# A change to a kernel

A Trainium2 kernel in raw Bass. Each change is traced through the code before it is run; then its result is given, and at the end why.

## The inputs

From the reference program:

~~~python
kernel_name = 'mk_decoder_preln_d2_seqx_r8_99a5a8'
~~~

The reference program's inputs, by name, type and shape:

~~~text
x: float32 [4, 256, 256]
ctx_2048: float32 [4, 256, 256]
itok_BxS_13_99985: int32 [4, 256]
L0_attn_Wqkv: float32 [256, 768]
L0_attn_Wo: float32 [256, 256]
L0_ffn_Wg: float32 [16, 256]
L0_ffn_W1: float32 [16, 176, 256]
L0_ffn_W3: float32 [16, 176, 256]
L0_ffn_W2: float32 [16, 256, 176]
L0_ffn_Ws1: float32 [352, 256]
L0_ffn_Ws3: float32 [352, 256]
L0_ffn_Ws2: float32 [256, 352]
L1_attn_w_qkv: float32 [768, 256]
L1_attn_w_proj: float32 [256, 256]
L1_ffn_w_gate: float32 [1024, 256]
L1_ffn_w_up: float32 [1024, 256]
L1_ffn_w_down: float32 [256, 1024]
L1_ffn_ln_weight: float32 [1024]
~~~

## The kernel

This version passes the check below. Parts that the changes do not touch are left out, as marked.

~~~python
from contextlib import ExitStack
import numpy as np
import concourse.bass as bass
from concourse import mybir
ALU = mybir.AluOpType
ACT = mybir.ActivationFunctionType
AX = mybir.AxisListType
F32 = mybir.dt.float32
F16 = mybir.dt.float16
BF16 = mybir.dt.bfloat16
I32 = mybir.dt.int32
U32 = mybir.dt.uint32
RADD = bass.bass_isa.ReduceOp.add
RMAX = bass.bass_isa.ReduceOp.max
P = 128
B, S, D = 4, 256, 256
T = B * S
KT = D // P
JT = S // P
H, HD = 16, 16
G4 = H // 4
QKV = 3 * D
INTER, E0 = 176, 16
SHARED = 2 * INTER
MOE_ROWS = E0 * INTER + SHARED
MOE_TILES = -(-MOE_ROWS // P)
MOE_PAD = MOE_TILES * P
E1, F1 = 4, 256
HASH_TILES = E1 * F1 // P
VOCAB = 12500
INNER = 1024
LN_EPS, RMS_EPS = 1e-5, 1e-6
ROUND = 12582912.0
# ... lines 34 to 36 left out
MASKED = -1e30
MAX_BANKS = (2, 4, 0)
W_COLS = KT * MOE_PAD
W_SLICE = W_COLS // B
TERN = 2048
C_ID, C_QK, C_KQ, C_COS, C_SIN, C_SELH, C_PAD = 0, P, 2 * P, 3 * P, 3 * P + 32, 3 * P + 64, 3 * P + 80
C_COLS = C_PAD + 12
# ... lines 44 to 59 left out
def selections():
    sel0 = np.zeros((33, MOE_PAD), np.float16)
    for e in range(E0):
        sel0[e, e * INTER:(e + 1) * INTER] = 1
        sel0[16 + e, e * INTER:(e + 1) * INTER] = 1
    sel0[32, E0 * INTER:MOE_ROWS] = 1
    sel1 = np.zeros((E1, E1 * F1), np.float16)
    for e in range(E1):
        sel1[e, e * F1:(e + 1) * F1] = 1
    return sel0, sel1
class Signal:
    def __init__(self, sem, per):
        self.sem, self.per = sem, per
    def at(self, turn, k):
        return turn * self.per + k
def decoder(nc, x, tok, w0, wg, ctxT, w1, w3, w2, tern, lnw, const, ident16, sel0, sel1, out):
    ctx = ExitStack()
    with ctx:
        cursor = [-(-nc.sbuf_base // 32) * 32]
        def sb(name, shape, dt, at=None):
            size = int(np.prod(shape[1:])) * {F32: 4, F16: 2, BF16: 2, I32: 4}[dt]
            if at is None:
                at = cursor[0]
                cursor[0] += -(-size // 32) * 32
            t = nc.alloc_sbuf_tensor_at(name, shape, dt, offset=at)
            assert at + size <= nc.sbuf_usable_end, (name, at + size)
            return t
        def sig(name, per=1):
            return Signal(ctx.enter_context(nc.semaphore(name)), per)
# ... lines 89 to 94 left out
        selh = sb("selh", [P, H, P], BF16)
        half = sb("half", [P, 11], F32)
        wt_at = cursor[0]
        w0h = sb("w0h", [P, 2080], F16)
# ... lines 99 to 125 left out
        st = sb("st", [P, JT, 6], F32)
        mv = sb("mv", [P, JT, 2], F32)
        ve = sb("ve", [P, JT], F32)
        rstd = sb("rstd", [P, JT], F32)
        y = sb("y", [P, JT, D], F32)
        yr = sb("yr", [P, JT, D], F32)
# ... lines 132 to 214 left out
        ff = sb("ff", [P, 2, INNER], F32, at=w_at + 47424)
        fyT = sb("fyT", [P, 2, KT, S], F16, at=w_at + 45376)
        ps = ctx.enter_context(nc.psum_tensor("ps", [P, 8, 512], F32))
        def bank16(n, dt=F16):
            return ps[:, n, :].bitcast(dt)
        ident = cst[:, C_ID:C_ID + P]
        d_x = sig("d_x")
        d_rest = sig("d_rest")
        d_c = sig("d_c")
        d_wqkv = sig("d_wqkv")
        d_w0 = sig("d_w0")
        d_ctx = sig("d_ctx")
        d_sel = sig("d_sel")
        d_wst = sig("d_wst", 48)
        d_abs = [sig("d_abs0", 16), sig("d_abs1", 16)]
        d_sel0 = sig("d_sel0")
        d_ts = [sig("d_ts0", 16), sig("d_ts1", 16)]
        d_lnw = sig("d_lnw")
        d_out = sig("d_out", 16)
        k_pool = sig("k_pool")
        k_dve = sig("k_dve")
        w0_hi = sig("w0_hi")
        w0_lo = sig("w0_lo")
        c_amax = sig("c_amax")
        c_all = sig("c_all")
        c_done = sig("c_done")
        c_hi = sig("c_hi")
        c_lo = sig("c_lo")
        t_ok = sig("t_ok")
        t_T = sig("t_T")
        stats = sig("stats")
        moments = sig("moments")
        veps = sig("veps")
        rstd_ok = sig("rstd_ok")
        y_ok = sig("y_ok")
        x_ok = sig("x_ok")
        fT = sig("fT")
        f_hi = sig("f_hi")
        f_lo = sig("f_lo")
        qkv_ok = sig("qkv_ok", 2)
        rope_ok = sig("rope_ok", 2)
        qk_hi = sig("qk_hi", 2)
        v_ok = sig("v_ok", 2)
        qk_st = sig("qk_st", 2)
        st_T = sig("st_T", 4)
        st_a = sig("st_a", 2)
        st_d = sig("st_d", 2)
        s_max = sig("s_max", 6)
        mx_ok = sig("mx_ok", 12)
        m_hi = sig("m_hi")
        m_lo = sig("m_lo")
        m_T = sig("m_T")
        m_ok = sig("m_ok")
        s_exp = sig("s_exp", 6)
        p_ok = sig("p_ok", 12)
        av_ok = sig("av_ok", 4)
        oT_ok = sig("oT_ok", 4)
        oo_ps = sig("oo_ps", 4)
        o_ok = sig("o_ok", 4)
        att_ok = sig("att_ok")
        v_step = sig("v_step")
        q_ok = sig("q_ok")
        q_T = sig("q_T")
        q_ev = sig("q_ev")
        xa_ok = sig("xa_ok")
        lg_ok = sig("lg_ok")
        lg_d = sig("lg_d")
        ctk_ok = sig("ctk_ok")
        lg_ex = sig("lg_ex")
        cw_T = sig("cw_T")
        cw_ok = sig("cw_ok")
        wst_hi = sig("wst_hi", 3)
        wst_lo = sig("wst_lo", 3)
        abs_ok = sig("abs_ok")
        p_step = sig("p_step")
        tern_q = sig("tern_q")
        tern_ok = sig("tern_ok")
        e_a = sig("e_a")
        e_b = sig("e_b")
        e_c = sig("e_c")
        e_sil = sig("e_sil")
        e_hb = sig("e_hb")
        e_hc = sig("e_hc")
        e_hi = sig("e_hi")
        e_lo = sig("e_lo")
        e_dn = sig("e_dn")
        f_gu = sig("f_gu", 2)
        f_sil = sig("f_sil", 2)
        f_h = sig("f_h", 2)
        f_w = sig("f_w", 2)
        f_sq = sig("f_sq")
        f_p = sig("f_p")
        f_q = sig("f_q")
        f_qT = sig("f_qT")
        f_ev = sig("f_ev")
        f_dn = sig("f_dn")
        f_add = sig("f_add")
        block = ctx.enter_context(nc.Block())
        x_v = x.rearrange("b (j p) d -> p b j d", p=P)
        out_v = out.rearrange("b (j p) d -> p b j d", p=P)
        xb = xs[:, :, :].rearrange("p (b j) d -> p b j d", b=B)
        def head(it):
            b = it % B
            return (b if b < 2 else 3 * b - 3) if it < B else 3 * B + (2 * b - 1 if b else 0)
        def context(b):
            return 3 * b + 2 if b < B - 1 else 3 * B - 2
        def router(b):
            return 3 * b + 4 if b < B - 2 else 2 * b + B + 1
        def tail(b):
            return 3 * B + (2 * b + 2 if b < B - 1 else 2 * B - 1)
        def q_head(b):
            return B + (2 * b - 1 if b else 0)
        def q_output(b):
            return B + (2 * b + 2 if b < B - 1 else 2 * B - 1)
        @block.sync
        def _(sp):
            sp.dma_start(xb[:, 0:1], x_v[:, 0:1]).then_inc(d_x.sem, 16)
            sp.dma_start(cst[:, :], const).then_inc(d_c.sem, 16)
            sp.dma_start(w0s[:, 0:KT * QKV], w0[:, 0:KT * QKV]).then_inc(d_wqkv.sem, 16)
            sp.dma_start(id16[:, :], ident16).then_inc(d_c.sem, 16)
            sp.dma_start(xb[:, 1:B], x_v[:, 1:B]).then_inc(d_rest.sem, 16)
            sp.dma_start(w0s[:, KT * QKV:2048], w0[:, KT * QKV:2048]).then_inc(d_w0.sem, 16)
            sp.dma_start(w0s[:, 2048:2080], wg).then_inc(d_w0.sem, 16)
            sp.dma_start(cs[:, :, :, :], ctxT).then_inc(d_ctx.sem, 16)
            sp.dma_start(sel1s[:, :], sel1).then_inc(d_sel.sem, 16)
            sp.dma_start(tki[:, :], tok).then_inc(d_sel.sem, 16)
            sp.wait_ge(w0_lo.sem, 2)
            def load_slices(b):
                for n, w in enumerate((w1, w3, w2)):
                    sp.dma_start(stage[:, n, :], w[:, bass.ds(b * W_SLICE, W_SLICE)]).then_inc(d_wst.sem, 16)
            load_slices(0)
            with sp.Fori(1, B) as b:
                sp.wait_ge(wst_lo.sem, b * 3)
                load_slices(b)
            sp.wait_ge(av_ok.sem, av_ok.at(B - 2, 4))
            sp.dma_start(sel0s[:, :], sel0).then_inc(d_sel0.sem, 16)
            sp.wait_ge(wst_lo.sem, 3 * B)
            for n in range(4):
                if n >= 2:
                    sp.wait_ge(abs_ok.sem, n - 1)
                sp.dma_start(tstage[:, n % 2, :], tern[:, n * TERN:(n + 1) * TERN]).then_inc(d_abs[n % 2].sem, 16)
            for n in range(4):
                sp.wait_ge(abs_ok.sem, n + 3 if n < 2 else 4)
                if n >= 2:
                    sp.wait_ge(tern_q.sem, n - 1)
                sp.dma_start(tstage[:, n % 2, :], tern[:, n * TERN:(n + 1) * TERN]).then_inc(d_ts[n % 2].sem, 16)
            sp.wait_ge(x_ok.sem, 2 * B + 2)
            sp.dma_start(lnwb[:, :], lnw[None, :].to_broadcast([P, INNER])).then_inc(d_lnw.sem, 16)
            with sp.Fori(0, B) as b:
                sp.wait_ge(f_add.sem, 2 * b + 2)
                sp.dma_start(out_v[:, bass.ds(b, 1)], xb[:, bass.ds(b, 1)]).then_inc(d_out.sem, 16)
            sp.wait_ge(d_out.sem, 16 * B)
        @block.gpsimd
        def _(g):
            def rsqrt_ln(ln):
                g.wait_ge(moments.sem, ln + 1)
                g.tensor_tensor(ve[:, :], mv[:, :, 1], half[:, 8:10], ALU.add).then_inc(veps.sem, 1)
                g.wait_ge(veps.sem, ln + 1)
                g.tensor_tensor(rstd[:, :], ve[:, :], half[:, 0:2], ALU.pow).then_inc(rstd_ok.sem, 1)
            def split_lo(b, n):
                g.wait_ge(wst_hi.sem, wst_hi.at(b, n + 1))
                g.tensor_tensor(wl[n][:, bass.ds(b * W_SLICE, W_SLICE)], stage[:, n, :],
                                wh[n][:, bass.ds(b * W_SLICE, W_SLICE)], ALU.subtract).then_inc(wst_lo.sem, 1)
            g.memset(half[:, 0:2], -0.5)
            g.memset(half[:, 2:8], -1.0)
            g.memset(half[:, 8:10], LN_EPS)
            g.memset(half[:, 10:11], RMS_EPS)
            for vt in vts:
                g.memset(vt[:, :, :, :], 0.0)
            g.memset(qst[:, :, :, 48:64], 0.0)
            g.memset(kst[:, :, :, 48:64], 0.0)
            g.memset(zero16[:, :], 0.0)
            g.memset(mtok[:, :, :, :], 0.0)
            g.memset(ctk[:, :, :], 1.0).then_inc(k_pool.sem, 1)
            g.wait_ge(k_pool.sem, 1)
            for vt in vts:
                g.memset(vt[:, :, :, HD:HD + 1], 1.0).then_inc(k_pool.sem, 1)
            rsqrt_ln(head(0))
            g.wait_ge(c_amax.sem, 1)
            g.partition_all_reduce(cam2[:, :], cam[:, :], P, RMAX).then_inc(c_all.sem, 1)
            g.wait_ge(d_ctx.sem, 16)
            g.tensor_scalar(ch[:, :, :, :], cs[:, :, :, :], 1.0, None, ALU.mult).then_inc(c_hi.sem, 1)
            g.wait_ge(c_hi.sem, 1)
            g.tensor_tensor(cl[:, :, :, :], cs[:, :, :, :], ch[:, :, :, :], ALU.subtract).then_inc(c_lo.sem, 1)
            rsqrt_ln(head(1))
            for b in range(B):
                if b:
                    rsqrt_ln(router(b - 1))
                split_lo(b, 0)
                split_lo(b, 1)
                rsqrt_ln(context(b))
                if b < B - 2:
                    rsqrt_ln(head(b + 2))
                split_lo(b, 2)
            rsqrt_ln(router(B - 1))
            n = 0
            g.wait_ge(abs_ok.sem, B)
            g.wait_ge(cw_ok.sem, B + 1)
            g.partition_all_reduce(aall[:, :], asum[:, :], P, RADD).then_inc(p_step.sem, 1)
            g.wait_ge(p_step.sem, 1)
            g.tensor_tensor(wsc[:, 2:5], aall[:, 2:8:2], aall[:, 3:8:2], ALU.add).then_inc(p_step.sem, 1)
            g.wait_ge(p_step.sem, 2)
            g.tensor_scalar(wms[:, 2:5], wsc[:, 2:5], 1.0 / (INNER * D), 1e-5, ALU.mult, ALU.max)
            g.tensor_scalar(wms[:, 0:1], aall[:, 0:1], 1.0 / (QKV * D), 1e-5, ALU.mult, ALU.max)
            g.tensor_scalar(wms[:, 1:2], aall[:, 1:2], 1.0 / (D * D), 1e-5, ALU.mult, ALU.max).then_inc(p_step.sem, 1)
            g.wait_ge(p_step.sem, 3)
            g.tensor_tensor(winv[:, :], wms[:, :], half[:, 2:7], ALU.pow).then_inc(p_step.sem, 1)
            g.wait_ge(p_step.sem, 4)
            rsqrt_ln(head(B))
            step = 4
            for n in range(4):
                g.wait_ge(d_ts[n % 2].sem, 16 * (n // 2 + 1))
                parts = [(0, QKV * KT, 0), (QKV * KT, TERN, 1)] if n == 0 else [(0, TERN, n + 1)]
                w = tstage[:, n % 2, :]
                for a, z, k in parts:
                    g.tensor_scalar(w[:, a:z], w[:, a:z], winv[:, k:k + 1], ROUND, ALU.mult, ALU.add).then_inc(p_step.sem, 1)
                step += len(parts)
                g.wait_ge(p_step.sem, step)
                g.tensor_scalar(w, w, ROUND - 1.0, ROUND + 1.0, ALU.max, ALU.min).then_inc(p_step.sem, 1)
                step += 1
                g.wait_ge(p_step.sem, step)
                g.tensor_scalar(wt[:, n, :], w, -ROUND, None, ALU.add).then_inc(tern_q.sem, 1)
            rsqrt_ln(head(B + 1))
            for b in range(B):
                rsqrt_ln(tail(b))
                if b < B - 2:
                    rsqrt_ln(head(B + b + 2))
            rsqrt_ln(5 * B)
            g.wait_ge(d_lnw.sem, 16)
            for t in range(2 * B):
                b, j = divmod(t, 2)
                if j == 0 and b < B - 1:
                    rsqrt_ln(5 * B + b + 1)
                if t >= 2:
                    g.wait_ge(f_q.sem, t - 1)
                for c in range(2):
                    g.wait_ge(f_h.sem, f_h.at(t, c + 1))
                    g.tensor_tensor(fw[:, j, c * 512:(c + 1) * 512], fh[:, j, c * 512:(c + 1) * 512],
                                    lnwb[:, c * 512:(c + 1) * 512], ALU.mult).then_inc(f_w.sem, 1)
                g.wait_ge(f_sq.sem, t + 1)
                g.tensor_tensor(sse[:, j:j + 1], ssq[:, j:j + 1], half[:, 10:11], ALU.add).then_inc(p_step.sem, 1)
                g.wait_ge(p_step.sem, step + t + 1)
                g.tensor_tensor(rms[:, j:j + 1], sse[:, j:j + 1], half[:, 0:1], ALU.pow).then_inc(f_p.sem, 1)
        @block.tensor
        def _(pe):
            def turn32(src, ready, value, bank=7):
                pe.wait_ge(ready, value)
                for kt in range(KT):
                    for j in range(JT):
                        mm = pe.transpose(ps[:, bank, kt * S + j * P:kt * S + (j + 1) * P],
                                          src[:, j, kt * P:(kt + 1) * P], ident)
                mm.then_inc(fT.sem, 1)
            def turn16(turn):
                pe.wait_ge(q_ok.sem, turn + 1)
                for kt in range(KT):
                    for j in range(JT):
                        mm = pe.transpose(bank16(7)[:, kt * S + j * P:kt * S + (j + 1) * P],
                                          qq[:, j, kt * P:(kt + 1) * P], id16[:, :])
                mm.then_inc(q_T.sem, 1)
            def three(out_ap, lh, ll, rh, rl):
                terms = [(lh, rh), (lh, rl), (ll, rh)]
                for n, (a, c) in enumerate(terms):
                    for kt in range(KT):
                        mm = pe.matmul(out_ap, a(kt), c(kt), start=(n == 0 and kt == 0), stop=(n == 2 and kt == KT - 1))
                return mm
            def unit(n):
                first = 8 * (n // 3)
                return ([first + 2 * i for i in range(4)], P) if n % 3 == 0 else \
                       ([first + 4 * (n % 3 - 1) + 2 * i for i in range(2)], S)
            def stack(it, u):
                if u == 0:
                    pe.wait_ge(qk_st.sem, qk_st.at(it, 2))
                    pe.wait_ge(v_ok.sem, v_ok.at(it, 2))
                if u == 2:
                    pe.wait_ge(st_a.sem, st_a.at(it, 1))
                if u == 3:
                    pe.wait_ge(st_d.sem, st_d.at(it, 1))
                src = (qst, kst)[u % 2]
                for pair in range(4):
                    for j in range(JT):
                        h = 8 * (u // 2) + 2 * pair
                        mm = pe.transpose(bank16(6 + u % 2)[:, pair * S + j * P:pair * S + (j + 1) * P],
                                          src[:, j, h:h + 2, :].rearrange("p h c -> p (h c)"), id16[:, :])
                mm.then_inc(st_T.sem, 1)
            def scores_max(it, n):
                qT, kT = qTs[it % 2], kTs[it % 2]
                if n % 3 == 0:
                    pe.wait_ge(st_a.sem, st_a.at(it, n // 3 + 1))
                    pe.wait_ge(st_d.sem, st_d.at(it, n // 3 + 1))
                if n >= 3:
                    pe.wait_ge(mx_ok.sem, mx_ok.at(it, 2 * (n - 3) + 2))
                elif n < 2 and it % B:
                    pe.wait_ge(p_ok.sem, p_ok.at(it - 1, 10 + 2 * n))
                elif n == 2 and it % B:
                    pe.wait_ge(o_ok.sem, o_ok.at(it - 1, 4))
                tiles, width = unit(n)
                qt = 0 if n % 3 == 0 else 1
                for par in range(2):
                    bank = ps[:, MAX_BANKS[n % 3] + par, :].rearrange("p (h k) -> p h k", k=width)
                    pe.matmul(bank[:, :, width - P:width], idb[:, :], mask_qk[:, 0:len(tiles), :],
                              start=True, stop=False, skip_group_check=True)
                for i, h in enumerate(tiles):
                    for par in range(2):
                        r = 64 * par
                        mm = pe.matmul(ps[:, MAX_BANKS[n % 3] + par, i * width:(i + 1) * width],
                                       qT[r:r + 48, h // 2, qt * P:(qt + 1) * P], kT[r:r + 48, h // 2, 0:width],
                                       start=False, stop=True, skip_group_check=True)
                mm.then_inc(s_max.sem, 1)
            def maxima_turned(it):
                pe.wait_ge(m_lo.sem, m_lo.at(it, 1))
                for j in range(JT):
                    mm = pe.transpose(bank16(0, BF16)[:, j * P:(j + 1) * P],
                                      mtok[:, j, :, :].rearrange("p a c -> p (a c)"), idb[:, :])
                mm.then_inc(m_T.sem, 1)
            def scores_exp(it, n):
                qT, kT = qTs[it % 2], kTs[it % 2]
                if n == 0:
                    pe.wait_ge(m_ok.sem, m_ok.at(it, 1))
                if n >= 2:
                    pe.wait_ge(p_ok.sem, p_ok.at(it, 2 * (n - 2) + 2))
                tiles, width = unit(n)
# ... lines 536 to 567 left out
            def back(it, grp):
                pe.wait_ge(oT_ok.sem, oT_ok.at(it, grp + 1))
                if grp:
                    pe.wait_ge(o_ok.sem, o_ok.at(it, grp))
                for j in range(JT):
                    mm = pe.transpose(ps[:, 1, j * P:(j + 1) * P], oTs[:, grp % 2, j * P:(j + 1) * P], ident)
                mm.then_inc(oo_ps.sem, 1)
            def first_turn(it):
                if it < B:
                    turn32(y, y_ok.sem, head(it) + 1)
                else:
                    turn16(q_head(it - B))
# ... lines 580 to 595 left out
            def router_turned(b):
                pe.wait_ge(ctk_ok.sem, b + 1)
                if b < B - 2:
                    pe.wait_ge(st_a.sem, st_a.at(b + 2, 2))
                for j in range(JT):
                    mm = pe.transpose(bank16(6)[:, j * P:(j + 1) * P], ctk[:, j, :], id16[:, :])
                mm.then_inc(cw_T.sem, 1)
            def router_norm_turned(b):
                turn32(yr, y_ok.sem, router(b) + 1, bank=0)
            def logits(b):
                pe.wait_ge(f_lo.sem, router(b) + 1)
                for j in range(JT):
                    t = b * S + j * P
                    mm = three(ps[:, 1, j * E0:(j + 1) * E0], lambda kt: yah[:, kt, t:t + P], lambda kt: yal[:, kt, t:t + P],
                               lambda kt: WG(w0h, kt), lambda kt: WG(w0l, kt))
                mm.then_inc(lg_ok.sem, 1)
# ... lines 612 to 653 left out
            def next_scores(it, more, ns):
                for n in ns:
                    if more:
                        scores_max(it + 1, n)
# ... lines 658 to 701 left out
                def inner(p, par, read):
                    products(p, par, read)
                    spread(p, par)
                def products(p, par, read):
                    if read is not None:
                        pe.wait_ge(e_hc.sem, read)
                    for w, bank, ready in ((gate, 2, e_a), (up, 4, e_b)):
                        if w is None:
                            continue
                        for m, (a, c) in enumerate(((0, 0), (0, 1), (1, 0))):
                            for kt in range(KT):
                                mm = pe.matmul(ps[:, bank + par, :], w(a, kt, p, par), (yah, yal)[c][:, kt, t0:t0 + 512],
                                               start=(m == 0 and kt == 0), stop=(m == 2 and kt == KT - 1))
                        mm.then_inc(ready.sem, 1)
                def spread(p, par):
                    pe.matmul(ps[:, 6 + par, :], sel(p, par), weights[:, t0:t0 + 512],
                              start=True, stop=True).then_inc(e_c.sem, 1)
                def outer(p, par, done, last):
                    pe.wait_ge(e_lo.sem, done)
                    for j in range(4):
                        for a, c in ((0, 0), (0, 1), (1, 0)):
                            mm = pe.matmul(ps[:, j // 2, (j % 2) * D:(j % 2 + 1) * D],
                                           (hh, hl)[a][:, par, j * P:(j + 1) * P], down(c, p, par),
                                           start=False, stop=last, skip_group_check=True)
                    mm.then_inc(e_dn.sem, 1)
# ... lines 727 to 749 left out
            W = lambda t, kt, a, z: t[:, kt * QKV + a:kt * QKV + z]
            WO = lambda t, kt: t[:, 1536 + kt * D:1536 + (kt + 1) * D]
            WG = lambda t, kt: t[:, 2048 + kt * E0:2048 + (kt + 1) * E0]
# ... lines 753 to 771 left out
            def last_routed():
                logits(B - 1)
                router_turned(B - 1)
                pe.wait_ge(cw_ok.sem, B + 1)
# ... lines 776 to 816 left out
            def rounded_turned(b):
                pe.wait_ge(q_ok.sem, 3 * B + b + 1)
                for kt in range(KT):
                    for j in range(JT):
                        mm = pe.transpose(bank16(6)[:, kt * S + j * P:kt * S + (j + 1) * P],
                                          qq[:, j, kt * P:(kt + 1) * P], id16[:, :])
                mm.then_inc(q_T.sem, 1)
# ... lines 824 to 851 left out
            def split_hi(turn, dst, bank=7):
                act.wait_ge(fT.sem, turn + 1)
                act.activation(dst, ps[:, bank, :].rearrange("p (k t) -> p k t", k=KT), ACT.Copy).then_inc(f_hi.sem, 1)
            def quantised(turn):
                act.wait_ge(q_T.sem, turn + 1)
                act.activation(yTh[:, :, :], bank16(7)[:, 0:KT * S].rearrange("p (k t) -> p k t", k=KT),
                               ACT.Copy).then_inc(q_ev.sem, 1)
            def stacks(it, j):
                act.wait_ge(rope_ok.sem, rope_ok.at(it, j + 1))
                q = rr[:, j, 0:D].rearrange("p (h c) -> p h c", h=H)
                k = rr[:, j, D:2 * D].rearrange("p (h c) -> p h c", h=H)
                act.activation(vts[it % 2][:, j, :, 0:HD], ps[:, 7, 0:D].rearrange("p (h c) -> p h c", h=H), ACT.Copy,
                               scale=1.0 if it < B else scal[:, j:j + 1]).then_inc(v_ok.sem, 1)
                for slot in range(2):
                    act.activation(qst[:, j, :, slot * HD:(slot + 1) * HD], q, ACT.Copy)
                    last = act.activation(kst[:, j, :, 2 * slot * HD:(2 * slot + 1) * HD], k, ACT.Copy)
                last.then_inc(qk_hi.sem, 1)
            def turned_queries(it, u):
                act.wait_ge(st_T.sem, st_T.at(it, 2 * u + 1))
                act.activation(qTs[it % 2][:, 4 * u:4 * u + 4, :], bank16(6)[:, :].rearrange("p (a t) -> p a t", a=4),
                               ACT.Copy).then_inc(st_a.sem, 1)
            def maxima_high(it):
                act.wait_ge(mx_ok.sem, mx_ok.at(it, 12))
                for j in range(JT):
                    last = act.activation(mtok[:, j, :, 0:H], nmx[:, j, None, :].to_broadcast([P, 2, H]), ACT.Copy)
                last.then_inc(m_hi.sem, 1)
            def maxima_turned(it):
                act.wait_ge(m_T.sem, m_T.at(it, 1))
                act.activation(mT[:, :], bank16(0, BF16)[:, 0:S], ACT.Copy).then_inc(m_ok.sem, 1)
            def exponentials(it, n):
                act.wait_ge(s_exp.sem, s_exp.at(it, n + 1))
                if n > 3:
                    act.wait_ge(av_ok.sem, av_ok.at(it, n - 3))
                for par in range(2):
                    dst = pk1[n // 3][:, par, :] if n % 3 == 0 else pk0[:, n % 3 - 1, par, :]
                    act.activation(dst, ps[:, 2 + 2 * (n % 2) + par, :], ACT.Exp,
                                   scale=float(HD) ** -0.5).then_inc(p_ok.sem, 1)
            def first_turn(it):
                if it < B:
                    split_hi(head(it), yTh[:, :, :])
                else:
                    quantised(q_head(it - B))
            def router_hi(b):
                split_hi(router(b), yah[:, :, b * S:(b + 1) * S], bank=0)
            def router_exp(b):
                act.wait_ge(lg_d.sem, b + 1)
                act.activation(lex[:, :, :], lgt[:, :, :], ACT.Exp).then_inc(lg_ex.sem, 1)
            def router_turned(b):
                act.wait_ge(cw_T.sem, b + 1)
                act.activation(cT[:, b * S:(b + 1) * S], bank16(6)[0:33, 0:S], ACT.Copy).then_inc(cw_ok.sem, 1)
            def slices(b, n):
                act.wait_ge(d_wst.sem, 48 * b + 48)
                if b == 1:
                    act.wait_ge(c_done.sem, 1)
                    act.wait_ge(c_lo.sem, 1)
                act.activation(wh[n][:, b * W_SLICE:(b + 1) * W_SLICE], stage[:, n, :], ACT.Copy).then_inc(wst_hi.sem, 1)
# ... lines 908 to 917 left out
                exponentials(it, 3)
                if router_of is not None:
                    router_exp(router_of)
                if more:
                    stacks(it + 1, 0)
                exponentials(it, 4)
                if more:
                    stacks(it + 1, 1)
                exponentials(it, 5)
                if it == 0:
                    slices(it, 0)
                if more:
                    turned_queries(it + 1, 0)
                    turned_queries(it + 1, 1)
                if it < B:
                    slices(it, 1)
                    slices(it, 2)
            def start(it):
                if it == 0:
                    act.wait_ge(d_wqkv.sem, 16)
                    act.activation(w0h[:, 0:first_cols], w0s[:, 0:first_cols], ACT.Copy).then_inc(w0_hi.sem, 1)
                first_turn(it)
                if it == 0:
                    act.wait_ge(d_w0.sem, 32)
                    act.activation(w0h[:, first_cols:], w0s[:, first_cols:], ACT.Copy).then_inc(w0_hi.sem, 1)
                    act.wait_ge(k_pool.sem, 3)
                stacks(it, 0)
                stacks(it, 1)
                if it == 0:
                    act.wait_ge(t_T.sem, 1)
                    act.activation(cT1[:, :], bank16(5)[0:E1, 0:T], ACT.Copy).then_inc(cw_ok.sem, 1)
                for u in range(2):
                    turned_queries(it, u)
                maxima_high(it)
                maxima_turned(it)
            start(0)
            for b in range(B):
                more = b < B - 1
                phase_a(b, more, b - 1 if b else None)
                split_hi(context(b), yTh[:, :, :])
                if b:
                    router_turned(b - 1)
                quantised(b)
                if more:
                    maxima_high(b + 1)
                    maxima_turned(b + 1)
            router_hi(B - 1)
            router_exp(B - 1)
            router_turned(B - 1)
            def magnitudes(n):
                act.wait_ge(d_abs[n % 2].sem, 16 * (n // 2 + 1))
                if n:
                    act.wait_ge(abs_ok.sem, n)
                w = tstage[:, n % 2, :]
                act.activation(absj[:, 0:1536], w[:, 0:1536], ACT.Abs, accum_out=asum[:, 2 * n:2 * n + 1])
                act.activation(absj[:, 1536:TERN], w[:, 1536:TERN], ACT.Abs,
                               accum_out=asum[:, 2 * n + 1:2 * n + 2]).then_inc(abs_ok.sem, 1)
            def tile(n, par, recycled):
                act.wait_ge(e_a.sem, n + 1)
                act.activation(sil[:, par, :], ps[:, 2 + par, :], ACT.Silu).then_inc(e_sil.sem, 1)
                act.wait_ge(e_hc.sem, n + 1)
                if recycled:
                    act.wait_ge(e_dn.sem, n - 1)
                act.activation(hh[:, par, :], hc[:, par, :], ACT.Copy).then_inc(e_hi.sem, 1)
            def experts(tiles, first, parts=()):
                for par in range(2):
                    tile(first + par, par, first > 0)
                    if par < len(parts):
                        magnitudes(parts[par])
                with act.Fori(1, tiles // 2) as p:
                    for par in range(2):
                        tile(2 * p + (first + par), par, True)
                if tiles % 2:
                    tile(first + tiles - 1, 0, True)
                for part in parts[2:]:
                    magnitudes(part)
            experts(MOE_TILES, 0, range(4))
            experts(MOE_TILES, MOE_TILES)
            start(B)
            for b in range(B):
                more = b < B - 1
                phase_a(B + b, more)
                quantised(q_output(b))
                if more:
                    maxima_high(B + b + 1)
                    maxima_turned(B + b + 1)
                split_hi(3 * B + b, yah[:, :, b * S:(b + 1) * S])
            for half_ in range(2):
                experts(HASH_TILES, 2 * MOE_TILES + half_ * HASH_TILES)
            def rounded_turned(b):
                act.wait_ge(q_T.sem, 3 * B + b + 1)
                act.activation(fyT[:, b % 2, :, :], bank16(6)[:, 0:KT * S].rearrange("p (k t) -> p k t", k=KT),
                               ACT.Copy).then_inc(q_ev.sem, 1)
            def silu(t, c):
                b, j = divmod(t, 2)
                u = 2 * t + c
                act.wait_ge(f_gu.sem, f_gu.at(u, 1))
                act.activation(fs[:, j, c * 512:(c + 1) * 512], ps[:, 2 * (u % 3), :], ACT.Silu,
                               scale=gg[:, b % 2, 0, j:j + 1]).then_inc(f_sil.sem, 1)
            def squares(t):
                j = t % 2
                act.wait_ge(f_h.sem, f_h.at(t, 2))
                act.activation(fsq[:, j, :], fh[:, j, :], ACT.Square, scale=float(INNER) ** -0.5,
                               accum_out=ssq[:, j:j + 1]).then_inc(f_sq.sem, 1)
            def down(t):
                act.wait_ge(f_qT.sem, t + 1)
                act.activation(fqT[:, t % 2, :, :], bank16(6)[:, :].rearrange("p (c t) -> p c t", c=8),
                               ACT.Copy).then_inc(f_ev.sem, 1)
            rounded_turned(0)
            silu(0, 0)
            silu(0, 1)
            for t in range(2 * B):
                more = t < 2 * B - 1
                if more:
                    silu(t + 1, 0)
                squares(t)
                if more:
                    silu(t + 1, 1)
                if t % 2 == 0 and t < 2 * B - 2:
                    rounded_turned(t // 2 + 1)
                if t:
                    down(t - 1)
            down(2 * B - 1)
        @block.vector
        def _(dve):
            start, count = [0], [0]
            sites = [0]
            def alone():
                dve.tensor_copy(idle[:, sites[0]:sites[0] + 1], cst[:, 0:1])
                sites[0] += 1
            def link(ins):
                count[0] += 1
                ins.then_inc(v_step.sem, 1)
                dve.wait_ge(v_step.sem, start[0] + count[0])
            TT, TS = dve.tensor_tensor, dve.tensor_scalar
            def to_e4m3(out16, src, e, m):
                for part in range(3):
                    link(to_e4m3_part(out16, src, e, m, part))
                return to_e4m3_part(out16, src, e, m, 3)
            def to_e4m3_part(out16, src, e, m, part):
                if part == 0:
                    return TS(e.bitcast(U32), src.bitcast(U32), 0x7F800000, None, ALU.bitwise_and)
                if part == 1:
                    return TS(m, e, FP8_LEAST, FP8_ROUND, ALU.max, ALU.mult)
                if part == 2:
                    return TT(e, src, m, ALU.add)
                return TT(out16, e, m, ALU.subtract)
            def moments_of(ln, b):
                for j in range(JT):
                    last = dve.bn_stats(st[:, j, :], tile_of(b, j))
                last.then_inc(stats.sem, 1)
                dve.wait_ge(stats.sem, ln + 1)
                for j in range(JT):
                    last = dve.bn_aggr(mv[:, j, :], st[:, j, :])
                last.then_inc(moments.sem, 1)
            def normalised(ln, b, dst=y):
                dve.wait_ge(rstd_ok.sem, ln + 1)
                for j in range(JT):
                    last = TS(dst[:, j, :], tile_of(b, j), mv[:, j, 0:1], rstd[:, j:j + 1], ALU.subtract, ALU.mult)
                last.then_inc(y_ok.sem, 1)
                dve.wait_ge(y_ok.sem, ln + 1)
            def tile_of(b, j):
                return xs[:, bass.ds(2 * b + j, 1), :].rearrange("p a d -> p (a d)")
            def constants_made():
                dve.wait_ge(d_c.sem, 32)
                dve.tensor_copy(idb[:, :], ident)
                dve.tensor_copy(mask_qk[:, :, :], cst[:, None, C_QK:C_QK + P].to_broadcast([P, 4, P]))
                dve.tensor_copy(mask_kq[:, :, :], cst[:, None, C_KQ:C_KQ + P].to_broadcast([P, 4, P]))
                dve.tensor_copy(gm[:, :, 4:12], cst[:, None, C_PAD:C_PAD + 8].to_broadcast([P, JT, 8]))
                dve.tensor_copy(mk[:, :, 16:20], cst[:, None, C_PAD:C_PAD + 4].to_broadcast([P, JT, 4]))
                dve.tensor_copy(selh[:, :, :], cst[:, C_SELH:C_SELH + H, None].to_broadcast([P, H, P])).then_inc(k_dve.sem, 1)
            def token_experts():
                dve.wait_ge(d_sel.sem, 32)
                dve.memset(tge[:, :, 0:1], 1.0)
                dve.memset(tge[:, :, E1:E1 + 1], 0.0)
                link(dve.tensor_copy(tkf[:, :], tki[:, :]))
                for e in range(1, E1):
                    last = TS(tge[:, :, e], tkf[:, :], float(e * (VOCAB // E1)), None, ALU.is_ge)
                link(last)
                TT(toh[:, :, :], tge[:, :, 0:E1], tge[:, :, 1:E1 + 1], ALU.subtract).then_inc(t_ok.sem, 1)
            def first_weights_low(part):
                a, z = ((0, KT * QKV), (KT * QKV, 2080))[part]
                dve.wait_ge(w0_hi.sem, part + 1)
                TT(w0l[:, a:z], w0s[:, a:z], w0h[:, a:z], ALU.subtract).then_inc(w0_lo.sem, 1)
            flat = lambda t: t[:, :, :, :].rearrange("p e k d -> p (e k d)")
            def context_amax():
                dve.wait_ge(d_ctx.sem, 16)
                dve.tensor_reduce(cam[:, :], blocks(cs), AX.X, ALU.max, apply_absolute_value=True).then_inc(c_amax.sem, 1)
            def context_scaled():
                dve.wait_ge(c_all.sem, 1)
                link(TS(cam[:, :], cam2[:, :], 1e-6, None, ALU.max))
                TS(csw[:, :, :, :].rearrange("p e k n -> p (e k n)"), cam[:, :], 1.0 / FP8_MAX, None, ALU.mult)
                link(dve.reciprocal(cri[:, :], cam[:, :]))
                link(TS(cam2[:, :], cri[:, :], FP8_MAX, None, ALU.mult))
                link(TT(blocks(cq), blocks(cs), cam2[:, :, None].to_broadcast([P, 16, P]), ALU.mult))
            def context_rounded(part):
                last = to_e4m3_part(flat(c8), flat(cq), flat(ce), flat(cm), part)
                if part < 3:
                    link(last)
                else:
                    last.then_inc(c_done.sem, 1)
            def split_lo(turn, dst, high, bank=7):
                dve.wait_ge(f_hi.sem, turn + 1)
                TT(dst, ps[:, bank, :].rearrange("p (k t) -> p k t", k=KT), high, ALU.subtract).then_inc(f_lo.sem, 1)
            def int8(src, scales):
                link(dve.tensor_reduce(am[:, 0:2], src[:, :, :], AX.X, ALU.max, apply_absolute_value=True))
                link(TS(sf[:, 0:2], am[:, 0:2], 1e-5, None, ALU.max))
                TS(sd[:, 0:2], sf[:, 0:2], 1.0 / 127.0, None, ALU.mult)
                link(dve.reciprocal(ri[:, 0:2], sf[:, 0:2]))
                link(TS(sc[:, 0:2], ri[:, 0:2], 127.0, None, ALU.mult))
                for dst, w in scales:
                    TS(dst, sd[:, 0:2], wms[:, w:w + 1], None, ALU.mult)
                for j in range(JT):
                    last = TS(qf[:, j, :], src[:, j, :], sc[:, j:j + 1], ROUND, ALU.mult, ALU.add)
                link(last)
                TS(qq[:, :, :], qf[:, :, :], -ROUND, 127.0, ALU.add, ALU.min).then_inc(q_ok.sem, 1)
            def low_parts(it, j):
                dve.wait_ge(qk_hi.sem, qk_hi.at(it, j + 1))
                q = rr[:, j, 0:D].rearrange("p (h c) -> p h c", h=H)
                k = rr[:, j, D:2 * D].rearrange("p (h c) -> p h c", h=H)
                TT(qst[:, j, :, 2 * HD:3 * HD], q, qst[:, j, :, 0:HD], ALU.subtract)
                TT(kst[:, j, :, HD:2 * HD], k, kst[:, j, :, 0:HD], ALU.subtract).then_inc(qk_st.sem, 1)
            def turned_keys(it, u):
                dve.wait_ge(st_T.sem, st_T.at(it, 2 * u + 2))
                dve.tensor_copy(kTs[it % 2][:, 4 * u:4 * u + 4, :],
                                bank16(7)[:, :].rearrange("p (a t) -> p a t", a=4)).then_inc(st_d.sem, 1)
            def maximum(it, n):
                dve.wait_ge(s_max.sem, s_max.at(it, n + 1))
                first = 8 * (n // 3) + (4 * (n % 3 - 1) if n % 3 else 0)
                heads, width = (4, P) if n % 3 == 0 else (2, S)
                for par in range(2):
                    dve.tensor_reduce(nmx[:, int(n % 3 > 0), first + par:first + 2 * heads:2],
                                      ps[:, MAX_BANKS[n % 3] + par, :].rearrange("p (h k) -> p h k", k=width),
                                      AX.X, ALU.max, negate=True).then_inc(mx_ok.sem, 1)
            def maxima_low(it):
                dve.wait_ge(m_hi.sem, m_hi.at(it, 1))
                for j in range(JT):
                    last = TT(mtok[:, j, :, H:2 * H], nmx[:, j, None, :].to_broadcast([P, 2, H]), mtok[:, j, :, 0:H], ALU.subtract)
                last.then_inc(m_lo.sem, 1)
            def turned(it, grp):
                dve.wait_ge(av_ok.sem, av_ok.at(it, grp + 1))
                dve.tensor_copy(oTs[:, grp % 2, :], ps[:, 0, 0:S]).then_inc(oT_ok.sem, 1)
            def normal(it, grp):
                dve.wait_ge(oo_ps.sem, oo_ps.at(it, grp + 1))
                heads = ps[:, 1, 0:S].rearrange("p (j h c) -> p j h c", j=JT, h=4)
                link(dve.reciprocal(rc[:, grp % 2, :, :], heads[:, :, :, HD]))
                for j in range(JT):
                    last = TT(o[:, j, 64 * grp:64 * grp + 64].rearrange("p (h c) -> p h c", h=4), heads[:, j, :, 0:HD],
                              rc[:, grp % 2, j, :, None].to_broadcast([P, 4, HD]), ALU.mult)
                last.then_inc(o_ok.sem, 1)
            def first_norm(it):
                normalised(head(it), it % B)
                if it >= B:
                    int8(y, [(scal[:, :], 0)])
            def first_low(it):
                if it < B:
                    split_lo(head(it), yTl[:, :, :], yTh[:, :, :])
            def queries_keys(it, j):
                dve.wait_ge(qkv_ok.sem, qkv_ok.at(it, j + 1))
                if it < B:
                    qk = ps[:, 6, :].rearrange("p (h c) -> p h c", c=HD)
                    cosb = cst[:, None, C_COS + HD * j:C_COS + HD * (j + 1)].to_broadcast([P, 2 * H, HD])
                    TT(rA[:, :].rearrange("p (h c) -> p h c", c=HD), qk, cosb, ALU.mult)
                    pairs = lambda t: t.rearrange("p (h c two) -> p h c two", c=HD // 2, two=2)
                    for s_ in range(2):
                        sinb = cst[:, C_SIN + HD * j:C_SIN + HD * (j + 1)].rearrange("p (c two) -> p c two", two=2)[:, None, :, s_]
                        last = TT(pairs(rB[:, :])[:, :, :, s_], pairs(ps[:, 6, :])[:, :, :, 1 - s_],
                                  sinb.to_broadcast([P, 2 * H, HD // 2]), ALU.mult)
                    link(last)
                    TT(rr[:, j, :], rA[:, :], rB[:, :], ALU.add).then_inc(rope_ok.sem, 1)
                else:
                    TS(rr[:, j, :], ps[:, 6, :], scal[:, j:j + 1], None, ALU.mult).then_inc(rope_ok.sem, 1)
                dve.wait_ge(rope_ok.sem, rope_ok.at(it, j + 1))
            def router_low(b):
                split_lo(router(b), yal[:, :, b * S:(b + 1) * S], yah[:, :, b * S:(b + 1) * S], bank=0)
            def router_scores(b):
                dve.wait_ge(lg_ok.sem, b + 1)
                lg = ps[:, 1, 0:2 * E0].rearrange("p (j e) -> p j e", j=JT)
                link(dve.tensor_reduce(lnm[:, :], lg, AX.X, ALU.max, negate=True))
                TT(lgt[:, :, :], lg, lnm[:, :, None].to_broadcast([P, JT, E0]), ALU.add).then_inc(lg_d.sem, 1)
            def router_groups(b):
                dve.wait_ge(lg_ex.sem, b + 1)
                link(dve.tensor_reduce(lsm[:, :], lex[:, :, :], AX.X, ALU.add))
                link(dve.reciprocal(lrc[:, :], lsm[:, :]))
                link(TT(prob[:, :, :], lex[:, :, :], lrc[:, :, None].to_broadcast([P, JT, E0]), ALU.mult))
                link(dve.tensor_reduce(gm[:, :, 0:4], prob[:, :, :].rearrange("p j (g e) -> p (j g) e", g=4), AX.X, ALU.max))
                for j in range(JT):
                    last = dve.max(gt[:, j, :], gm[:, j, 0:8])
                link(last)
                link(dve.tensor_copy(gt[:, :, 2:8], gm[:, :, 4:10]))
                for j in range(JT):
                    last = dve.match_replace(gr[:, j, :], gt[:, j, :], gm[:, j, :], 0.0)
                link(last)
                link(TT(gs[:, :, :], gm[:, :, 0:4], gr[:, :, 0:4], ALU.is_gt))
                link(TS(gs1[:, :, :], gs[:, :, :], -1.0, None, ALU.add))
            def router_experts(b):
                for j in range(JT):
                    last = TT(cw[:, j, :].rearrange("p (g e) -> p g e", g=4), prob[:, j, :].rearrange("p (g e) -> p g e", g=4),
                              gs[:, j, :, None].to_broadcast([P, 4, 4]), ALU.mult)
                link(last)
                for j in range(JT):
                    last = TT(mk[:, j, 0:E0].rearrange("p (g e) -> p g e", g=4), cw[:, j, :].rearrange("p (g e) -> p g e", g=4),
                              gs1[:, j, :, None].to_broadcast([P, 4, 4]), ALU.add)
                link(last)
                for j in range(JT):
                    last = dve.max(tt[:, j, :], mk[:, j, 0:E0])
                link(last)
                link(dve.tensor_copy(tt[:, :, 4:8], mk[:, :, 16:20]))
                for j in range(JT):
                    last = dve.match_replace(mr[:, j, :], tt[:, j, :], mk[:, j, :], 0.0)
                link(last)
# ... lines 1229 to 1281 left out
            def next_maxima(it, more, ns):
                for n in ns:
                    if more:
                        maximum(it + 1, n)
# ... lines 1286 to 1312 left out
            def phase_b0(b, more):
                split_lo(context(b), yTl[:, :, :], yTh[:, :, :])
                next_maxima(b, more, (0, 1))
                dve.wait_ge(att_ok.sem, b + 1)
                TT(xj(b), xj(b), ps[:, 6, :].rearrange("p (j d) -> p j d", j=JT), ALU.add).then_inc(x_ok.sem, 1)
                dve.wait_ge(x_ok.sem, 2 * b + 1)
                moments_of(context(b), b)
# ... lines 1320 to 1322 left out
                link(dve.tensor_reduce(am[:, 0:4], four(y), AX.X, ALU.max, apply_absolute_value=True))
                link(TS(sf[:, 0:4], am[:, 0:4], 1e-4, None, ALU.max))
                TS(sd[:, 0:4], sf[:, 0:4], 1.0 / FP8_MAX, None, ALU.mult)
                link(dve.reciprocal(ri[:, 0:4], sf[:, 0:4]))
                link(TS(sc[:, 0:4], ri[:, 0:4], FP8_MAX, None, ALU.mult))
                link(TT(four(qf), four(y), sc[:, 0:4, None].to_broadcast([P, 4, P]), ALU.mult))
                to_e4m3(qq[:, :, :].rearrange("p j d -> p (j d)"), qf[:, :, :].rearrange("p j d -> p (j d)"),
# ... lines 1330 to 1342 left out
                link(TT(scaled, ps[:, 6:8, :].rearrange("p j (k n c) -> p (j k n) c", k=KT, n=2),
                        cmb[:, :, :, :].rearrange("p j k n -> p (j k n)")[:, :, None].to_broadcast([P, 8, P]), ALU.mult))
                link(TT(xj(b), xj(b), rr[:, :, 0:D], ALU.add))
                TT(xj(b), xj(b), rr[:, :, D:2 * D], ALU.add).then_inc(x_ok.sem, 1)
                dve.wait_ge(x_ok.sem, 2 * b + 2)
            for b in range(B):
# ... lines 1349 to 1356 left out
            def tile(n, par, up):
                dve.wait_ge(e_sil.sem, n + 1)
                if up:
                    dve.wait_ge(e_b.sem, n + 1)
                TT(hb[:, par, :], sil[:, par, :], ps[:, (4 if up else 2) + par, :], ALU.mult).then_inc(e_hb.sem, 1)
                dve.wait_ge(e_hb.sem, n + 1)
                dve.wait_ge(e_c.sem, n + 1)
                TT(hc[:, par, :], hb[:, par, :], ps[:, 6 + par, :], ALU.mult).then_inc(e_hc.sem, 1)
                dve.wait_ge(e_hi.sem, n + 1)
                TT(hl[:, par, :], hc[:, par, :], hh[:, par, :], ALU.subtract).then_inc(e_lo.sem, 1)
            def experts(tiles, first, up, half_):
                for par in range(2):
                    tile(first + par, par, up)
                with dve.Fori(1, tiles // 2) as p:
                    for par in range(2):
                        tile(2 * p + (first + par), par, up)
                if tiles % 2:
                    tile(first + tiles - 1, 0, up)
                dve.wait_ge(e_dn.sem, first + tiles)
                xh = xs[:, 4 * half_:4 * half_ + 4, :].rearrange("p n d -> p (n d)")
                TT(xh, xh, ps[:, 0:2, :].rearrange("p a c -> p (a c)"), ALU.add).then_inc(x_ok.sem, 1)
            experts(MOE_TILES, 0, True, 0)
            dve.wait_ge(x_ok.sem, 2 * B + 1)
# ... lines 1380 to 1385 left out
            for b in range(B):
# ... lines 1387 to 1391 left out
                for j in range(JT):
                    last = dve.scalar_tensor_tensor(tile_of(b, j), ps[:, 6, j * D:(j + 1) * D], scal[:, j:j + 1],
                                                    tile_of(b, j), ALU.mult, ALU.add)
                last.then_inc(x_ok.sem, 1)
                next_maxima(it, more, (4, 5))
# ... lines 1397 to 1407 left out
            def rounded_norm(b):
                normalised(5 * B + b, b)
                int8(y, [(gg[:, b % 2, 0, :], 2), (gg[:, b % 2, 1, :], 3)])
            def hidden(t):
                b, j = divmod(t, 2)
                for c in range(2):
                    u = 2 * t + c
                    dve.wait_ge(f_gu.sem, f_gu.at(u, 2))
                    dve.wait_ge(f_sil.sem, u + 1)
                    cols = slice(c * 512, (c + 1) * 512)
                    dve.scalar_tensor_tensor(fh[:, j, cols], ps[:, 2 * (u % 3) + 1, :], gg[:, b % 2, 1, j:j + 1],
                                             fs[:, j, cols], ALU.mult, ALU.mult).then_inc(f_h.sem, 1)
            def largest(t):
                j = t % 2
                dve.wait_ge(f_w.sem, f_w.at(t, 2))
                link(dve.tensor_reduce(ga[:, j:j + 1], fw[:, j, :], AX.X, ALU.max, apply_absolute_value=True))
            def rounded(t):
                j = t % 2
                one = slice(j, j + 1)
                dve.wait_ge(f_p.sem, t + 1)
                link(TS(gb[:, one], ga[:, one], rms[:, one], 1e-5, ALU.mult, ALU.max))
                TS(gf[:, one], gb[:, one], wms[:, 4:5], 1.0 / 127.0, ALU.mult, ALU.mult)
                link(dve.reciprocal(gc[:, one], gb[:, one]))
                link(TS(gd[:, one], gc[:, one], 127.0, rms[:, one], ALU.mult, ALU.mult))
                link(TS(ff[:, j, :], fw[:, j, :], gd[:, one], ROUND, ALU.mult, ALU.add))
                TS(fq[:, j, :], ff[:, j, :], -ROUND, 127.0, ALU.add, ALU.min).then_inc(f_q.sem, 1)
            def added(t):
                b, j = divmod(t, 2)
                dve.wait_ge(f_dn.sem, t + 1)
                dve.scalar_tensor_tensor(tile_of(b, j), ps[:, 7, 0:D], gf[:, j:j + 1], tile_of(b, j),
                                         ALU.mult, ALU.add).then_inc(f_add.sem, 1)
            dve.wait_ge(x_ok.sem, 3 * B + 3)
            moments_of(5 * B, 0)
# ... lines 1441 to 1461 left out
def kernel(x, ctx_2048, itok_BxS_13_99985, L0_attn_Wqkv, L0_attn_Wo, L0_ffn_Wg, L0_ffn_W1, L0_ffn_W3, L0_ffn_W2,
# ... lines 1463 to 1466 left out
    def rows(w):
        w = np.asarray(w)
        return np.ascontiguousarray(w.reshape(-1, P, w.shape[1]).transpose(1, 0, 2).reshape(P, -1))
    def padded(w):
        w = np.concatenate([np.asarray(a) for a in w])
        return np.concatenate([w, np.zeros((MOE_PAD - MOE_ROWS, w.shape[1]), w.dtype)])
# ... lines 1473 to 1491 left out
    args = {n: nc.dram_tensor(f"in_{n}", a.shape, mybir.dt.from_np(a.dtype), kind="ExternalInput").ap()
            for n, a in arrays.items()}
    out = nc.dram_tensor("out_x", (B, S, D), F32, kind="ExternalOutput").ap()
# ... lines 1495 to 1498 left out
~~~

## The check

Each version is built for the chip and then run in the instruction-level simulator with its race detector on. The run must end, and the outputs must be finite and agree with the reference within bounds. A version can fail by a data race, a semaphore race, a deadlock, NaN or inf, wrong values, a read of memory that it has not written, or a refusal by the build. The simulator fills memory that was never written with NaN and refuses most reads of bytes that still belong to an earlier tile.

## Change 1, to the kernel above

~~~diff
--- before.py
+++ after.py
@@ -368,9 +368,7 @@
         def _(g):
             def rsqrt_ln(ln):
                 g.wait_ge(moments.sem, ln + 1)
-                g.tensor_tensor(ve[:, :], mv[:, :, 1], half[:, 8:10], ALU.add).then_inc(veps.sem, 1)
-                g.wait_ge(veps.sem, ln + 1)
-                g.tensor_tensor(rstd[:, :], ve[:, :], half[:, 0:2], ALU.pow).then_inc(rstd_ok.sem, 1)
+                g.tensor_scalar(rstd[:, :], mv[:, :, 1], LN_EPS, -0.5, ALU.add, ALU.pow).then_inc(rstd_ok.sem, 1)
             def split_lo(b, n):
                 g.wait_ge(wst_hi.sem, wst_hi.at(b, n + 1))
                 g.tensor_tensor(wl[n][:, bass.ds(b * W_SLICE, W_SLICE)], stage[:, n, :],
~~~

### Trace

1. There is one hunk, in `rsqrt_ln` on the gpsimd queue. Removed: the add of `mv[:, :, 1]` and `half[:, 8:10]` into `ve`, its `veps` increment, the `veps` wait, and the pow of `ve` with `half[:, 0:2]` into `rstd`. Added: one `tensor_scalar` reading `mv[:, :, 1]`, with immediates `LN_EPS` and `-0.5`, ops add then pow, writing `rstd` and incrementing `rstd_ok` by 1. No PSUM bank is touched. All operands are F32 SBUF.

2. Shapes. `mv` is [P, 2, 2], so `mv[:, :, 1]` is [P, 2] with a step of 2 elements. `rstd` is [P, 2]. Both have two elements per partition, and the partition comes from dim 0. The strided input was already an operand of the removed add. F32 addresses stay 4-byte aligned, since `sb` rounds the cursor to 32 bytes. The shape closes.

3. Value. With op0 = add and op1 = pow, the result is (var + 1e-5) ** -0.5. The old memsets put `LN_EPS` in columns 8 and 9 and -0.5 in columns 0 and 1, so the formula is the same. Are the operands reversed? The neighbouring `g.tensor_scalar(wms[:, 2:5], ..., 1.0 / (INNER * D), 1e-5, ALU.mult, ALU.max)` has the same positional order: scalar, scalar, op, op. For var = 1 the result is about 0.999995. The base is positive, since bn_aggr's variance is nonnegative and eps is added, so NaN is not produced.

4. Legality. Is pow usable by gpsimd in the scalar form? The queue already runs ALU.pow in `tensor_tensor`, and two-op immediates in `tensor_scalar` with mult/max and max/min. The combination itself has no printed use, and the Trainium skill does not say whether pow is refused there. No printed line shows a refusal; this remains a residual uncertainty, not a demonstrated fault.

5. The producer of `mv`. DVE `moments_of` waits for `stats`, issues bn_aggr for j = 0 and 1, and the last increments `moments`. The new instruction waits `moments >= ln + 1`: 1 on the first trip, 13 at `head(4)` = 12, 21 at 5*B = 20. The remaining three run to ln = 23, value 24. Both bn_aggr are on the one DVE queue, which the Trainium skill's PSUM page calls strict FIFO; the increment is on the second. The producer's ordering is unchanged.

6. Overwrites of `mv`. Could the next bn_aggr overtake the read? `normalised` waits `rstd_ok >= ln + 1`, which the new instruction raises on completion, hence after its read of `mv`. It then reads `mv` and `rstd`, increments `y_ok`, and waits for it before going on. If the next statistics follow that wait, both buffers are free. Some callers of `moments_of` lie in omitted lines, but this edge came through the same two semaphores before; `veps` was never waited on by DVE.

7. Order of ln on Pool. Trips go 0, 1; then b=0: context 2, head(2) 3; b=1: router(0) 4, context 5, head(3) 6; b=2: router(1) 7, context 8; b=3: router(2) 9, context 10; router(3) 11; head(4) 12. Later: head(5) 13, tail 14, head 15, 16, 17, 18, 19, then 20 to 23. Each call gives `rstd_ok` one increment, so the totals match `ln + 1` throughout.

8. Did the lost `veps` wait order something else? The Trainium skill warns that consecutive Pool instructions are no barrier between Q7 cores. The removed wait covered the `ve` write-to-read pair, and that pair is gone. The new instruction has no Pool-produced input. Its output follows the previous `rstd` write through `rstd_ok`, DVE, then `moments`. Elsewhere `split_lo` has its own `wst_hi` wait, the ternary steps use `p_step`, and `winv`'s read of `half` stays behind `k_pool.sem, 1`. `p_step` counts (`step`) never included `veps`, so they are unaffected.

9. Leftovers. `veps` is still allocated, with no printed wait left on it, so nothing hangs. `ve` and `half[:, 8:10]` are merely unread; `half[:, 0:1]` and `half[:, 10:11]` still feed the rms steps after `k_pool`.

10. Weighing. No race, lost count or changed value follows from the printed code. The riskiest new access is the direct read of `mv[:, :, 1]` into pow, closed by `g.wait_ge(moments.sem, ln + 1)` before it and the `rstd_ok` wait in `normalised` after it. The remaining doubt is a build refusal of pow in this form. The forecast is a pass.

Verdict before the run: it passes the check (chance of passing: 88 in 100).

### Result

The version was refused by the build.

~~~text
AssertionError: tensor_scalar on nc.gpsimd: op0=add and op1=pow must each be one of bypass, add, subtract, mult, max, min, is_equal, is_gt, is_ge, is_le, is_lt, the Pool engine's TENSOR_SCALAR op set (neuron-cc: NCC_IXCG966 "Instruction engine check failed (Pool)"; a bit-vector op pair is a Vector-engine-only form there, NCC_IBIR766). not_equal and the bit-vector ops run on nc.vector.tensor_scalar; divide, pow, mod and abs_max on neither engine's tensor_scalar
  line 1493, in kernel: decoder(nc, out=out, **args)
  line 367, in decoder: @block.gpsimd
  line 390, in _: rsqrt_ln(head(0))
  line 371, in rsqrt_ln: g.tensor_scalar(rstd[:, :], mv[:, :, 1], LN_EPS, -0.5, ALU.add, ALU.pow).then_inc(rstd_ok.sem, 1)
~~~

## Why change 1 failed

Another version passed the same check. Against the failing version:

~~~diff
--- before.py
+++ after.py
@@ -367,15 +367,14 @@
         @block.gpsimd
         def _(g):
             def rsqrt_ln(ln):
-                g.wait_ge(moments.sem, ln + 1)
-                g.tensor_scalar(rstd[:, :], mv[:, :, 1], LN_EPS, -0.5, ALU.add, ALU.pow).then_inc(rstd_ok.sem, 1)
+                g.wait_ge(veps.sem, ln + 1)
+                g.tensor_tensor(rstd[:, :], ve[:, :], half[:, 0:2], ALU.pow).then_inc(rstd_ok.sem, 1)
             def split_lo(b, n):
                 g.wait_ge(wst_hi.sem, wst_hi.at(b, n + 1))
                 g.tensor_tensor(wl[n][:, bass.ds(b * W_SLICE, W_SLICE)], stage[:, n, :],
                                 wh[n][:, bass.ds(b * W_SLICE, W_SLICE)], ALU.subtract).then_inc(wst_lo.sem, 1)
             g.memset(half[:, 0:2], -0.5)
             g.memset(half[:, 2:8], -1.0)
-            g.memset(half[:, 8:10], LN_EPS)
             g.memset(half[:, 10:11], RMS_EPS)
             for vt in vts:
                 g.memset(vt[:, :, :, :], 0.0)
@@ -1068,6 +1067,8 @@
                 for j in range(JT):
                     last = dve.bn_aggr(mv[:, j, :], st[:, j, :])
                 last.then_inc(moments.sem, 1)
+                dve.wait_ge(moments.sem, ln + 1)
+                TS(ve[:, :], mv[:, :, 1], LN_EPS, None, ALU.add).then_inc(veps.sem, 1)
             def normalised(ln, b, dst=y):
                 dve.wait_ge(rstd_ok.sem, ln + 1)
                 for j in range(JT):
~~~

The changed `rsqrt_ln` issues `g.tensor_scalar(rstd[:, :], mv[:, :, 1], LN_EPS, -0.5, ALU.add, ALU.pow)`. By the message, a `tensor_scalar` on `nc.gpsimd` must take both ops from a fixed list: bypass, add, subtract, mult, max, min and five comparisons (is_equal, is_gt, is_ge, is_le, is_lt). `ALU.add` is on it and `ALU.pow` is not, and the message adds that pow belongs to neither engine's `tensor_scalar`. The first call, `rsqrt_ln(head(0))`, trips the assertion while the Pool block is being built, so nothing is simulated.

The rule comes from the message. The passing kernel kept to it by splitting the work: in `rsqrt_ln`, pow ran only as `g.tensor_tensor(rstd[:, :], ve[:, :], half[:, 0:2], ALU.pow)`, with the exponent read from a filled buffer.

Hunk 1 of the repair removes the refused instruction and restores that `tensor_tensor`, behind a wait on `veps`. Hunk 2 supplies `ve` and `veps` by a DVE `TS` with `ALU.add` alone, after a wait on `moments`. This is a cure: no pow remains in a `tensor_scalar`.

On a chip. The build refuses this version, so no program exists and nothing reaches a chip.

The trace in hindsight. Step 4 went wrong. It asked whether pow is usable in the scalar form, noted that "The combination itself has no printed use", and still left it as "a residual uncertainty, not a demonstrated fault". It inferred support from two separate facts, pow in `tensor_tensor` and other op pairs in `tensor_scalar`, though legality is set per instruction form. Step 10 kept the build refusal as a mere remaining doubt and forecast a pass, which was wrong for the same reason.

The printed code gave a strong hint, short of proof. Every Pool pow is a `tensor_tensor` against constants memset into `half`: `rstd`, `winv` and `rms` alike. Filling `half[:, 0:2]` and `half[:, 2:8]` merely to hold -0.5 and -1.0 would be pointless if an immediate exponent were accepted. Printed Pool `tensor_scalar` calls use only mult, add, max and min.

Step 7 left router(0) to router(3) and the counts standing correctly. Step 9 names only `half[:, 0:1]` and `half[:, 10:11]` as still read; `winv` also reads `half[:, 2:7]`, as step 8 implies. Neither affects the result.

To carry over. When a change folds a `tensor_tensor` into a `tensor_scalar` with immediates on gpsimd, check each ALU op against the set allowed for that instruction form on that engine. For pow, the message says neither gpsimd's nor the Vector engine's `tensor_scalar` takes it.
